# A change to a kernel

A Trainium2 kernel in Tile. Each change is traced through the code before it is run; then its result is given, and at the end why.

## The inputs

From the reference program:

~~~python
kernel_name = 'mk_gnn_resnorm_d1_gnn_r8_62d724'
~~~

The reference program's inputs, by name, type and shape:

~~~text
x: float32 [8192, 256]
src: int32 [131072]
dst: int32 [131072]
edge_attr_64: float32 [131072, 64]
L0_gnn_w_e: float32 [64, 256]
L0_gnn_b_e: float32 [256]
L0_gnn_w1: float32 [256, 256]
L0_gnn_b1: float32 [256]
L0_gnn_w2: float32 [256, 256]
L0_gnn_b2: float32 [256]
L0_gnn_bn1_g: float32 [256]
L0_gnn_bn1_b: float32 [256]
L0_gnn_in_w: float32 [768, 256]
L0_gnn_in_b: float32 [768]
L0_gnn_out_w: float32 [256, 256]
L0_gnn_out_b: float32 [256]
L0_gnn_bn2_g: float32 [256]
L0_gnn_bn2_b: float32 [256]
L0_gnn_m_w1: float32 [256, 512]
L0_gnn_m_b1: float32 [512]
L0_gnn_m_w2: float32 [512, 256]
L0_gnn_m_b2: float32 [256]
L0_gnn_bn3_g: float32 [256]
L0_gnn_bn3_b: float32 [256]
~~~

## The kernel

This version passes the check below.

~~~python
from contextlib import ExitStack
import concourse.bass as bass
import concourse.tile as tile
from concourse import mybir
from concourse.bass import ds
from concourse.masks import make_identity
from concourse._compat import with_exitstack
FP = mybir.dt.float32
I32 = mybir.dt.int32
AF = mybir.ActivationFunctionType
ALU = mybir.AluOpType
AX = mybir.AxisListType
PSUM = bass.MemoryType.PSUM
DRAM = bass.MemoryType.DRAM
PE = mybir.EngineType.PE
P = 128
N, C, E, ED, H, NPG = 8192, 256, 131072, 64, 4, 32
DH = C // H
KC = C // P
BE = 1024
NB = E // BE
NH = 4
WN = P // NH
TJ = BE // NH // P
TB = NH * TJ
NPB = N // NB
WB = 3 * NPB
CH = 512
NCH = N // CH
BPC = NB // NCH
TN = CH // P
GT = P // NPG
NX = 8
ND = 2
AGG_ROWS = N + 2 * P
TE = 8
RS = 1.0 / (1.0 + 1e-5) ** 0.5
LN_EPS = 1e-5
VECS = ["b1", "b2", "bn1_g", "bn1_b", "in_b", "out_b", "bn2_g", "bn2_b", "m_b1", "m_b2", "bn3_g", "bn3_b"]
@with_exitstack
def gnn_kernel(ctx: ExitStack, tc: tile.TileContext, x, src, dst, edge_attr, w, out):
    nc = tc.nc
    const = ctx.enter_context(tc.tile_pool(name="const", bufs=1))
    dram = ctx.enter_context(tc.tile_pool(name="dram", bufs=1, space=DRAM))
    srcd = const.tile([P, ND * NH, TJ], I32, name="srcd")
    nc.sync.dma_start(srcd, src[0 : ND * BE].rearrange("(g p j) -> p g j", p=P, j=TJ))
    ident = const.tile([P, P], FP, name="ident")
    make_identity(nc, ident)
    iota_n = const.tile([P, WB], FP, name="iota_n")
    nc.gpsimd.iota(iota_n, pattern=[[1, WB]], base=0, channel_multiplier=0, allow_small_or_imprecise_dtypes=True)
    iota_p = const.tile([P, 1], FP, name="iota_p")
    nc.gpsimd.iota(iota_p, pattern=[[0, 1]], base=0, channel_multiplier=1, allow_small_or_imprecise_dtypes=True)
    eps_t = const.tile([P, 1], FP, name="eps_t")
    nc.vector.memset(eps_t, LN_EPS)
    xb = dram.tile([N, C], FP, name="xb")
    agg = dram.tile([AGG_ROWS, C], FP, name="agg")
    srci = const.tile([P, NB, TB], I32, name="srci")
    rel = const.tile([P, NB, TB], FP, name="rel")
    wrow = const.tile([P, NB], FP, name="wrow")
    width = const.tile([1, 1], I32, name="width")
    we = const.tile([P, C], FP, name="we")
    be = const.tile([P, C], FP, name="be")
    w1 = const.tile([P, KC, C], FP, name="w1")
    w2 = const.tile([P, KC, C], FP, name="w2")
    mw1 = const.tile([P, KC, 2 * C], FP, name="mw1")
    mw2 = const.tile([P, 2 * KC, C], FP, name="mw2")
    inT = const.tile([P, KC, 3 * C], FP, name="inT")
    outT = const.tile([P, KC, C], FP, name="outT")
    nrows = sum(w[v].shape[0] // P for v in VECS)
    vec = const.tile([P, nrows], FP, name="vec")
    col = {}
    r = 0
    for v in VECS:
        n = w[v].shape[0] // P
        col[v] = (r, n)
        r += n
    def v_(name, i=0, n=1):
        return vec[:, col[name][0] + i : col[name][0] + i + n]
    bd = const.tile([P, TN, H, GT, NPG], FP, name="bd")
    s1 = const.tile([P, KC], FP, name="s1")
    s2 = const.tile([P, KC], FP, name="s2")
    s3 = const.tile([P, KC], FP, name="s3")
    s12 = const.tile([P, KC], FP, name="s12")
    cA = const.tile([P, KC], FP, name="cA")
    c3 = const.tile([P, KC], FP, name="c3")
    fast = ExitStack()
    epool = fast.enter_context(tc.tile_pool(name="edge", bufs=1))
    npool = fast.enter_context(tc.tile_pool(name="node", bufs=1))
    xs_of = {}
    def gather(b):
        xs = epool.tile([P, NH, TJ, C], FP, name="xs", tag="xs", bufs=5)
        for h in range(NH):
            for j in range(TJ):
                idx = srcd[:, b * NH + h, j : j + 1] if b < ND else srci[:, b, h * TJ + j : h * TJ + j + 1]
                nc.gpsimd.indirect_dma_start(
                    out=xs[:, h, j, :],
                    out_offset=None,
                    in_=x if b < NX else xb[:, :],
                    in_offset=bass.IndirectOffsetOnAxis(ap=idx, axis=0),
                )
        xs_of[b] = xs
    ea_of = {}
    def load_edges(b):
        ea = epool.tile([P, NH, TJ * ED], FP, name="ea", tag="ea", bufs=4)
        nc.sync.dma_start(
            ea, edge_attr[b * BE : (b + 1) * BE, :].rearrange("(h p j) d -> p h (j d)", h=NH, j=TJ)
        )
        ea_of[b] = ea
    gather(0)
    load_edges(0)
    gather(1)
    with tc.tile_pool(name="setup", bufs=1) as sp, tc.tile_pool(name="setup_ps", bufs=4, space=PSUM) as sps:
        srci_r = sp.tile([P, BE], I32, name="srci_r", tag="list", bufs=3)
        dsti_r = sp.tile([P, BE], I32, name="dsti_r", tag="list", bufs=3)
        nc.sync.dma_start(srci_r, src.rearrange("(s e) -> s e", s=NB))
        nc.sync.dma_start(dsti_r, dst.rearrange("(s e) -> s e", s=NB))
        nc.scalar.dma_start(be, w["b_e"][None, :].to_broadcast([P, C]))
        for h in range(2):
            nc.scalar.dma_start(we[h * ED : (h + 1) * ED, :], w["w_e"])
        in_r = sp.tile([P, 3 * KC, C], FP, name="in_r")
        out_r = sp.tile([P, KC, C], FP, name="out_r")
        nc.scalar.dma_start(in_r, w["in_w"].rearrange("(o p) c -> p o c", p=P))
        vec_r = sp.tile([nrows, P], FP, name="vec_r")
        for v in VECS:
            r, n = col[v]
            nc.scalar.dma_start(vec_r[r : r + n, :], w[v].rearrange("(r p) -> r p", p=P))
        nc.scalar.dma_start(out_r, w["out_w"].rearrange("(o p) c -> p o c", p=P))
        nc.scalar.dma_start(w1, w["w1"].rearrange("(k p) m -> p k m", p=P))
        nc.scalar.dma_start(w2, w["w2"].rearrange("(k p) m -> p k m", p=P))
        nc.scalar.dma_start(mw1, w["m_w1"].rearrange("(k p) m -> p k m", p=P))
        nc.scalar.dma_start(mw2, w["m_w2"].rearrange("(k p) m -> p k m", p=P))
        load_edges(1)
        srcf = sp.tile([P, NH, P, TJ], FP, name="srcf", tag="list", bufs=3)
        nc.vector.tensor_copy(srcf.rearrange("s h p j -> s (h p j)"), srci_r)
        dstf = sp.tile([P, NH, P, TJ], FP, name="dstf", tag="list", bufs=3)
        nc.vector.tensor_copy(dstf.rearrange("s h p j -> s (h p j)"), dsti_r)
        for h in range(NH):
            ps = sps.tile([P, TJ, NB], FP, name="ps", tag="ps")
            for j in range(TJ):
                nc.tensor.transpose(ps[:, j, :], srcf[:, h, :, j], ident)
            nc.vector.tensor_copy(srci[:, :, h * TJ : (h + 1) * TJ].rearrange("p s j -> p j s"), ps)
        dst3 = dstf.rearrange("s h p j -> s h (p j)")
        lo = sp.tile([P, NH], FP, name="lo")
        hi = sp.tile([P, NH], FP, name="hi")
        nc.vector.tensor_reduce(lo, dst3, AX.X, ALU.min)
        nc.vector.tensor_reduce(hi, dst3, AX.X, ALU.max)
        nc.vector.tensor_sub(dst3, dst3, lo[:, :, None].to_broadcast([P, NH, BE // NH]))
        for h in range(NH):
            ps = sps.tile([P, TJ, NB], FP, name="ps", tag="ps")
            for j in range(TJ):
                nc.tensor.transpose(ps[:, j, :], dstf[:, h, :, j], ident)
            nc.vector.tensor_copy(rel[:, :, h * TJ : (h + 1) * TJ].rearrange("p s j -> p j s"), ps)
        base = sp.tile([P, 1], FP, name="base")
        nc.vector.tensor_scalar(base, iota_p, float(NPB), float(-NPB), ALU.mult, ALU.add)
        over = sp.tile([P, 3, NH], FP, name="over")
        nc.vector.tensor_sub(over[:, 0, :], hi, lo)
        nc.vector.tensor_scalar(over[:, 0, :], over[:, 0, :], float(WN - 1), None, ALU.subtract)
        nc.vector.tensor_scalar(lo, lo, base, None, ALU.subtract)
        nc.vector.tensor_scalar(over[:, 1, :], lo, -1.0, None, ALU.mult)
        nc.vector.tensor_scalar(over[:, 2, :], hi, base, float(WB - 1), ALU.subtract, ALU.subtract)
        worst = sp.tile([P, 1], FP, name="worst")
        nc.vector.tensor_reduce(worst, over.rearrange("p a h -> p (a h)"), AX.X, ALU.max)
        lo2 = sp.tile([P, NH, WN], FP, name="lo2")
        nc.vector.tensor_copy(lo2, lo[:, :, None].to_broadcast([P, NH, WN]))
        iota_w = sp.tile([P, 1], FP, name="iota_w")
        nc.vector.tensor_copy(iota_w, iota_p)
        for h in range(1, NH):
            step = sp.tile([P, 1], FP, name="step", tag="step", bufs=2)
            nc.vector.tensor_scalar(step, iota_p, float(h * WN), float(-WN), ALU.is_ge, ALU.mult)
            nc.vector.tensor_add(iota_w, iota_w, step)
        ps = sps.tile([P, 2, NB], FP, name="ps", tag="ps")
        nc.tensor.transpose(ps[:, 0, :], lo2.rearrange("p h n -> p (h n)"), ident)
        nc.tensor.transpose(ps[:, 1, :], worst.to_broadcast([P, P]), ident)
        nc.vector.tensor_scalar(wrow, ps[:, 0, :], iota_w, None, ALU.add)
        widthf = sp.tile([1, 1], FP, name="widthf")
        nc.vector.tensor_reduce(widthf, ps[0:1, 1, :], AX.X, ALU.max)
        nc.vector.tensor_scalar(widthf, widthf, 0.0, None, ALU.max)
        nc.vector.tensor_copy(width, widthf)
        nc.vector.memset(bd, 0.0)
        for rows, cols, no in ((in_r, inT, 3 * KC), (out_r, outT, KC)):
            for o in range(no):
                ps = sps.tile([P, KC, P], FP, name="ps", tag="ps")
                for k in range(KC):
                    nc.tensor.transpose(ps[:, k, :], rows[:, o, k * P : (k + 1) * P], ident)
                nc.scalar.copy(cols[:, :, o * P : (o + 1) * P], ps)
        ps = sps.tile([P, nrows], FP, name="ps", tag="ps")
        nc.tensor.transpose(ps, vec_r, ident[:nrows, :nrows])
        nc.vector.tensor_copy(vec, ps)
        for s, g in ((s1, "bn1_g"), (s2, "bn2_g"), (s3, "bn3_g")):
            nc.vector.tensor_scalar(s, v_(g, 0, KC), RS, None, ALU.mult)
        nc.vector.tensor_add(s12, s1, s2)
        t1 = sp.tile([P, KC], FP, name="t1")
        t2 = sp.tile([P, KC], FP, name="t2")
        nc.vector.tensor_mul(t1, s1, v_("b2", 0, KC))
        nc.vector.tensor_mul(t2, s2, v_("out_b", 0, KC))
        nc.vector.tensor_add(t1, t1, v_("bn1_b", 0, KC))
        nc.vector.tensor_add(t2, t2, v_("bn2_b", 0, KC))
        nc.vector.tensor_add(cA, t1, t2)
        t3 = sp.tile([P, KC], FP, name="t3")
        nc.vector.tensor_mul(t3, s3, v_("m_b2", 0, KC))
        nc.vector.tensor_add(c3, t3, v_("bn3_b", 0, KC))
        for c in range(NCH):
            tag = ("h1", "y", "zT", "y")[c % 4]
            xp = npool.tile([P, TN, C], FP, name="xp", tag=tag, bufs=2 if tag == "y" else 1)
            rows = slice(c * CH, (c + 1) * CH)
            nc.sync.dma_start(xp, x[rows, :].rearrange("(p t) c -> p t c", p=P))
            nc.vector.tensor_add(xp, xp, be[:, None, :].to_broadcast([P, TN, C]))
            nc.sync.dma_start(xb[rows, :].rearrange("(p t) c -> p t c", p=P), xp)
    def attention(n0, st, pool, bank):
        xn = st["xn"] = pool.tile([P, TN, C], FP, name="xn", tag="xn", bufs=3)
        nc.sync.dma_start(xn, x[ds(n0, CH), :].rearrange("(t p) c -> p t c", p=P))
        xT = st["xT"] = pool.tile([P, KC, CH], FP, name="xT", tag="xT", bufs=3)
        hA = st["hA"] = pool.tile([P, KC, CH], FP, name="hA", tag="hA", bufs=3)
        for k in range(KC):
            ps = bank()
            for t in range(TN):
                nc.tensor.transpose(ps[:, t * P : (t + 1) * P], xn[:, t, k * P : (k + 1) * P], ident)
            nc.scalar.copy(xT[:, k, :], ps)
            nc.scalar.activation(
                hA[:, k, :], xT[:, k, :], AF.Identity, scale=s12[:, k : k + 1], bias=cA[:, k : k + 1]
            )
        yield 0.9
        qk = pool.tile([P, 2 * KC, CH], FP, name="qk", tag="qk")
        for o in range(2 * KC):
            ps = bank()
            for k in range(KC):
                nc.tensor.matmul(
                    ps, inT[:, k, o * P : (o + 1) * P], xT[:, k, :], start=(k == 0), stop=(k == KC - 1)
                )
            nc.scalar.activation(qk[:, o, :], ps, AF.Identity, bias=v_("in_b", o))
            yield 1.7
        vn = pool.tile([P, TN, C], FP, name="vn", tag="vn")
        for t0 in range(0, TN, 2):
            ps = bank()
            for t in range(t0, t0 + 2):
                for k in range(KC):
                    nc.tensor.matmul(
                        ps[:, (t - t0) * C : (t - t0 + 1) * C],
                        xT[:, k, t * P : (t + 1) * P],
                        inT[:, k, 2 * C :],
                        start=(k == 0),
                        stop=(k == KC - 1),
                    )
            nc.vector.tensor_copy(vn[:, t0 : t0 + 2, :].rearrange("p t c -> p (t c)"), ps)
            yield 1.7
        pr = pool.tile([P, TN, H, NPG], FP, name="pr", tag="pr")
        for hh in range(H // 2):
            two = [bank(), bank()]
            for t in range(TN):
                for s in range(2):
                    a = t * P
                    nc.tensor.matmul(
                        two[s][:, a : a + P],
                        qk[s * DH : (s + 1) * DH, hh, a : a + P],
                        qk[s * DH : (s + 1) * DH, KC + hh, a : a + P],
                        start=True,
                        stop=True,
                    )
            for s in range(2):
                ps4 = two[s].rearrange("p (t k) -> p t k", t=TN)
                for g in range(GT):
                    q = slice(g * NPG, (g + 1) * NPG)
                    nc.scalar.copy(pr[q, :, 2 * hh + s, :], ps4[q, :, q])
            yield 0.9
        prf = pr.rearrange("p t h k -> p (t h k)")
        pr3 = pr.rearrange("p t h k -> p (t h) k")
        mx = pool.tile([P, TN * H], FP, name="mx", tag="mx")
        nc.vector.tensor_reduce(mx, pr3, AX.X, ALU.max)
        nc.vector.tensor_sub(pr3, pr3, mx[:, :, None].to_broadcast([P, TN * H, NPG]))
        nc.scalar.activation(prf, prf, AF.Exp, scale=1.0 / DH**0.5)
        sm = pool.tile([P, TN * H], FP, name="sm", tag="sm")
        nc.vector.tensor_reduce(sm, pr3, AX.X, ALU.add)
        nc.vector.reciprocal(sm, sm)
        nc.vector.tensor_mul(pr3, pr3, sm[:, :, None].to_broadcast([P, TN * H, NPG]))
        for g in range(GT):
            q = slice(g * NPG, (g + 1) * NPG)
            nc.vector.transpose(bd[q, :, :, g, :].rearrange("p t h q -> p (t h) q"), pr3[q])
        yield 0.0
        oT = pool.tile([P, KC, CH], FP, name="oT", tag="oT")
        for k in range(KC):
            ps = bank()
            for t in range(TN):
                for s in range(2):
                    h = 2 * k + s
                    nc.tensor.matmul(
                        ps[s * DH : (s + 1) * DH, t * P : (t + 1) * P],
                        vn[:, t, h * DH : (h + 1) * DH],
                        bd[:, t, h].rearrange("p g q -> p (g q)"),
                        start=True,
                        stop=True,
                    )
            nc.scalar.activation(oT[:, k, :], ps, AF.Identity, bias=v_("in_b", 2 * KC + k))
            yield 0.9
        for o in range(KC):
            ps = bank()
            for k in range(KC):
                nc.tensor.matmul(
                    ps, outT[:, k, o * P : (o + 1) * P], oT[:, k, :], start=(k == 0), stop=(k == KC - 1)
                )
            nc.vector.scalar_tensor_tensor(
                hA[:, o, :], ps, s2[:, o : o + 1], hA[:, o, :], op0=ALU.mult, op1=ALU.add
            )
            yield 1.7
    def dense(n0, st, pool, bank):
        xn, tT, hA = st["xn"], st["xT"], st["hA"]
        def layer(wt, nk, o, act):
            ps = bank()
            for k in range(nk):
                nc.tensor.matmul(
                    ps, wt[:, k, o * P : (o + 1) * P], act[:, k, :], start=(k == 0), stop=(k == nk - 1)
                )
            return ps
        h1 = pool.tile([P, KC, CH], FP, name="h1", tag="h1")
        for o in range(KC):
            nc.scalar.activation(h1[:, o, :], layer(w1, KC, o, tT), AF.Relu, bias=v_("b1", o))
            yield 1.7
        for o in range(KC):
            nc.vector.scalar_tensor_tensor(
                hA[:, o, :], layer(w2, KC, o, h1), s1[:, o : o + 1], hA[:, o, :], op0=ALU.mult, op1=ALU.add
            )
            yield 1.7
        m1 = pool.tile([P, 2 * KC, CH], FP, name="m1", tag="m1")
        for o in range(2 * KC):
            nc.scalar.activation(m1[:, o, :], layer(mw1, KC, o, hA), AF.Relu, bias=v_("m_b1", o))
            yield 1.7
        zT = pool.tile([P, KC, CH], FP, name="zT", tag="zT")
        for o in range(KC):
            nc.scalar.activation(
                zT[:, o, :], hA[:, o, :], AF.Identity, scale=s3[:, o : o + 1], bias=c3[:, o : o + 1]
            )
        for o in range(KC):
            nc.vector.scalar_tensor_tensor(
                zT[:, o, :], layer(mw2, 2 * KC, o, m1), s3[:, o : o + 1], zT[:, o, :], op0=ALU.mult, op1=ALU.add
            )
            yield 3.4
        y = pool.tile([P, TN, C], FP, name="y", tag="y", bufs=2)
        st6 = pool.tile([P, TN, 6], FP, name="st", tag="st")
        mv = pool.tile([P, TN, 2], FP, name="mv", tag="mv")
        for t2 in range(0, TN, 2):
            ps = bank()
            for t in range(2):
                for k in range(KC):
                    nc.tensor.transpose(
                        ps[:, t * C + k * P : t * C + (k + 1) * P],
                        zT[:, k, (t2 + t) * P : (t2 + t + 1) * P],
                        ident,
                    )
            nc.vector.tensor_add(y[:, t2 : t2 + 2, :], ps.rearrange("p (t c) -> p t c", t=2), xn[:, t2 : t2 + 2, :])
        for t in range(TN):
            nc.vector.bn_stats(st6[:, t, :], y[:, t, :])
            nc.vector.bn_aggr(mv[:, t, :], st6[:, t, :])
        rstd = pool.tile([P, TN], FP, name="rstd", tag="rstd")
        nc.scalar.activation(rstd, mv[:, :, 1], AF.Sqrt, bias=eps_t)
        nc.vector.reciprocal(rstd, rstd)
        for t in range(TN):
            nc.vector.tensor_scalar(
                y[:, t, :], y[:, t, :], mv[:, t, 0:1], rstd[:, t : t + 1], ALU.subtract, ALU.mult
            )
        nc.sync.dma_start(out[ds(n0, CH), :].rearrange("(t p) c -> p t c", p=P), y)
        yield 0.9
    pps = fast.enter_context(tc.tile_pool(name="fast_ps", bufs=1, space=PSUM))
    chunk = [{} for _ in range(NCH)]
    def bank():
        return pps.tile([P, CH], FP, name="at", tag="at", bufs=2)
    eaT_of, ws_of, l2_of = {}, {}, {}
    def edge_transpose(b):
        ea = ea_of.pop(b)
        tp = pps.tile([P, TB // 2, P], FP, name="tp", tag="sm", bufs=1)
        for u in range(TB // 2):
            h, jj = divmod(u, TJ // 2)
            nc.tensor.transpose(tp[:, u, :], ea[:, h, jj * P : (jj + 1) * P], ident)
        eaT = epool.tile([P, TB // 2, P], FP, name="eaT", tag="eaT", bufs=2)
        nc.scalar.copy(eaT, tp)
        eaT_of[b] = eaT
    def edge_products(b):
        eaT, xs = eaT_of.pop(b), xs_of[b]
        for h in range(0, NH, 2):
            pe = [pps.tile([P, 2, C], FP, name=f"pe{i}", tag=f"pe{i}", bufs=2) for i in range(2)]
            for u in range(2):
                for i in range(2):
                    rows = slice(i * ED, (i + 1) * ED)
                    nc.tensor.matmul(pe[i][:, u, :], eaT[rows, h + u, :], we[rows, :], start=True, stop=True)
            for i in range(2):
                half = xs[:, h : h + 2, i, :]
                nc.vector.tensor_add(half, pe[i], half)
                if b < NX:
                    nc.vector.tensor_add(half, half, be[:, None, :].to_broadcast([P, 2, C]))
            nc.scalar.activation(xs[:, h : h + 2], xs[:, h : h + 2], AF.Relu)
    def edge_sums(b):
        xs = xs_of.pop(b)
        oh = epool.tile([P, TB, WN], FP, name="oh", tag="oh", bufs=2)
        nc.vector.tensor_tensor(
            oh,
            iota_n[:, None, :WN].to_broadcast([P, TB, WN]),
            rel[:, b, :, None].to_broadcast([P, TB, WN]),
            ALU.is_equal,
        )
        pw = pps.tile([P, C], FP, name="pw", tag="sm", bufs=1)
        for j in range(TJ):
            for h in range(NH):
                nc.tensor.matmul(
                    pw[h * WN : (h + 1) * WN, :], oh[:, h * TJ + j, :], xs[:, h, j, :],
                    start=(j == 0), stop=(j == TJ - 1),
                )
        ws = epool.tile([P, C], FP, name="ws", tag="ws", bufs=2)
        nc.scalar.copy(ws, pw)
        ws_of[b] = ws
    def edge_place(b):
        i, odd = divmod(b, 2)
        ws = ws_of.pop(b)
        oh2 = epool.tile([P, WB], FP, name="oh2", tag="oh2", bufs=2)
        nc.vector.tensor_scalar(oh2, iota_n, wrow[:, b : b + 1], None, ALU.is_equal)
        if not odd:
            l2_of[i] = pps.tile([P, KC, 4 * NPB], FP, name="l2", tag="l2", bufs=1)
        l2 = l2_of[i]
        for k in range(KC):
            nc.tensor.matmul(
                l2[:, k, odd * NPB : odd * NPB + WB], ws[:, k * P : (k + 1) * P], oh2,
                start=(not odd and k == 0), stop=bool(odd), skip_group_check=True,
            )
        if odd:
            n = 2 * i * NPB - NPB
            for c in range(max(n, 0) // CH, (min(n + 4 * NPB, N) - 1) // CH + 1):
                a, z = max(n, c * CH), min(n + 4 * NPB, (c + 1) * CH)
                xT = chunk[c]["xT"][:, :, a - c * CH : z - c * CH]
                nc.vector.tensor_add(xT, l2[:, :, a - n : z - n], xT)
    class Work:
        def __init__(self):
            self.gens, self.owed = [], 0.0
        def add(self, *gens):
            self.gens += gens
        def run(self, us):
            self.owed += us
            while self.gens and self.owed > 0:
                g = self.gens.pop(0)
                t = next(g, None)
                if t is not None:
                    self.owed -= t
                    self.gens.append(g)
            if not self.gens:
                self.owed = min(self.owed, 0.0)
    work = Work()
    PER = 39.0 / BPC
    with tc.manual_schedule(engines={PE}):
        for c in range(2):
            for _ in attention(c * CH, chunk[c], npool, bank):
                pass
        edge_transpose(0)
        for b in range(NB + 1):
            if b + 2 < NB:
                load_edges(b + 2)
                gather(b + 2)
            if b % BPC == 3:
                c = b // BPC
                if c + 1 < NCH and c >= 1:
                    work.add(attention((c + 1) * CH, chunk[c + 1], npool, bank))
                if c >= 1:
                    work.add(dense((c - 1) * CH, chunk[c - 1], npool, bank))
            if b + 1 < NB:
                edge_transpose(b + 1)
            if b < NB:
                edge_products(b)
            work.run(PER / 2)
            if b >= 1:
                edge_sums(b - 1)
            work.run(PER / 2)
            if b >= 1:
                edge_place(b - 1)
        work.run(1e9)
        for _ in dense((NCH - 1) * CH, chunk[NCH - 1], npool, bank):
            pass
    fast.close()
    wide = nc.values_load(width[0:1, 0:1])
    with tc.If(wide > 0):
        with tc.tile_pool(name="gen", bufs=1) as pool, tc.tile_pool(name="gen_ps", bufs=1, space=PSUM) as ps_pool:
            iota_g = pool.tile([P, P], FP, name="iota_g")
            nc.vector.tensor_copy(iota_g, iota_n[:, :P])
            before = pool.tile([P, P], FP, name="before")
            nc.vector.tensor_scalar(before, iota_g, iota_p, None, ALU.is_lt)
            spare = pool.tile([P, 1], FP, name="spare")
            nc.vector.tensor_scalar(spare, iota_p, float(AGG_ROWS - P), None, ALU.add)
            zeros = pool.tile([P, C], FP, name="zeros")
            nc.vector.memset(zeros, 0.0)
            nc.sync.dma_start(
                agg.rearrange("(p r) c -> p r c", p=P), zeros[:, None, :].to_broadcast([P, AGG_ROWS // P, C])
            )
            with tc.For_i(0, E, P * TE) as e0:
                ea = pool.tile([P, TE, ED], FP, name="gea")
                nc.sync.dma_start(ea, edge_attr[ds(e0, P * TE), :].rearrange("(p j) d -> p j d", j=TE))
                si = pool.tile([P, TE], I32, name="gsi")
                nc.sync.dma_start(si, src[ds(e0, P * TE)].rearrange("(p j) -> p j", j=TE))
                di = pool.tile([P, TE], I32, name="gdi")
                nc.sync.dma_start(di, dst[ds(e0, P * TE)].rearrange("(p j) -> p j", j=TE))
                df = pool.tile([P, TE], FP, name="gdf")
                nc.vector.tensor_copy(df, di)
                xs = pool.tile([P, TE, C], FP, name="gxs")
                for j in range(TE):
                    nc.gpsimd.indirect_dma_start(
                        out=xs[:, j, :],
                        out_offset=None,
                        in_=xb[:, :],
                        in_offset=bass.IndirectOffsetOnAxis(ap=si[:, j : j + 1], axis=0),
                    )
                for j in range(TE):
                    tp = ps_pool.tile([ED, P], FP, name="gtp", bufs=1)
                    nc.tensor.transpose(tp, ea[:, j, :], ident)
                    et = pool.tile([ED, P], FP, name="get", bufs=2)
                    nc.scalar.copy(et, tp)
                    pe = ps_pool.tile([P, C], FP, name="gpe", bufs=2)
                    nc.tensor.matmul(pe, et, we[:ED, :], start=True, stop=True)
                    msg = pool.tile([P, C], FP, name="gmsg", bufs=2)
                    nc.vector.tensor_add(msg, pe, xs[:, j, :])
                    nc.scalar.activation(msg, msg, AF.Relu)
                    d = df[:, j : j + 1]
                    pt = ps_pool.tile([P, P], FP, name="gpt", bufs=1)
                    nc.tensor.transpose(pt, d.to_broadcast([P, P]), ident)
                    same = pool.tile([P, P], FP, name="gsame", bufs=2)
                    nc.vector.tensor_scalar(same, pt, d, None, ALU.is_equal)
                    pw = ps_pool.tile([P, C], FP, name="gpw", bufs=2)
                    nc.tensor.matmul(pw, same, msg, start=True, stop=True)
                    ws = pool.tile([P, C], FP, name="gws", bufs=2)
                    nc.vector.tensor_copy(ws, pw)
                    dup = pool.tile([P, 4], FP, name="gdup", bufs=2)
                    scr = pool.tile([P, P], FP, name="gscr", bufs=2)
                    nc.vector.scalar_tensor_tensor(
                        scr, same, 1.0, before, op0=ALU.mult, op1=ALU.mult, accum_out=dup[:, 0:1]
                    )
                    nc.vector.tensor_scalar(dup[:, 1:2], dup[:, 0:1], 0.0, None, ALU.is_gt)
                    nc.vector.tensor_sub(dup[:, 2:3], spare, d)
                    nc.vector.tensor_mul(dup[:, 3:4], dup[:, 1:2], dup[:, 2:3])
                    wi = pool.tile([P, 1], I32, name="gwi", bufs=2)
                    nc.vector.tensor_add(wi, dup[:, 3:4], d)
                    nc.gpsimd.indirect_dma_start(
                        out=agg[:, :],
                        out_offset=bass.IndirectOffsetOnAxis(ap=wi[:, :1], axis=0),
                        in_=ws,
                        in_offset=None,
                        compute_op=ALU.add,
                    )
        with tc.tile_pool(name="gfin", bufs=1) as pool, tc.tile_pool(name="gfin_ps", bufs=1, space=PSUM) as ps_pool:
            def gbank():
                return ps_pool.tile([P, CH], FP, name="gat", tag="gat", bufs=4)
            with tc.For_i(0, N, CH) as n0:
                st = {}
                for _ in attention(n0, st, pool, gbank):
                    pass
                tn = pool.tile([P, TN, C], FP, name="tn")
                nc.sync.dma_start(tn, agg[ds(n0, CH), :].rearrange("(t p) c -> p t c", p=P))
                for k in range(KC):
                    ps = gbank()
                    for t in range(TN):
                        nc.tensor.transpose(ps[:, t * P : (t + 1) * P], tn[:, t, k * P : (k + 1) * P], ident)
                    nc.vector.tensor_add(st["xT"][:, k, :], ps, st["xT"][:, k, :])
                for _ in dense(n0, st, pool, gbank):
                    pass
_WEIGHTS = ["w_e", "b_e", "w1", "b1", "w2", "b2", "bn1_g", "bn1_b", "in_w", "in_b", "out_w", "out_b",
            "bn2_g", "bn2_b", "m_w1", "m_b1", "m_w2", "m_b2", "bn3_g", "bn3_b"]
_INS = ["x", "src", "dst", "edge_attr_64"] + [f"L0_gnn_{n}" for n in _WEIGHTS]
def kernel(**inputs):
    import numpy as _np
    import concourse.bacc as _bacc
    from concourse.bass_utils import run_bass_kernel_spmd as _run
    nc = _bacc.Bacc("TRN2", target_bir_lowering=False, num_devices=1)
    arrays, args = {}, {}
    for name in _INS:
        a = _np.ascontiguousarray(inputs[name])
        arrays[f"in_{name}_dram"] = a
        args[name] = nc.dram_tensor(
            f"in_{name}_dram", a.shape, mybir.dt.from_np(a.dtype), kind="ExternalInput"
        ).ap()
    out = nc.dram_tensor("out_0_dram", (N, C), FP, kind="ExternalOutput").ap()
    with tile.TileContext(nc) as tc:
        gnn_kernel(
            tc, args["x"], args["src"], args["dst"], args["edge_attr_64"],
            {n: args[f"L0_gnn_{n}"] for n in _WEIGHTS}, out,
        )
    r = _run(nc, [arrays], core_ids=[0])
    return r.results[0]["out_0_dram"]
~~~

## The check

Each version is built for the chip and then run in the instruction-level simulator with its race detector on. The run must end, and the outputs must be finite and agree with the reference within bounds. A version can fail by a data race, a semaphore race, a deadlock, NaN or inf, wrong values, a read of memory that it has not written, or a refusal by the build. The simulator fills memory that was never written with NaN and refuses most reads of bytes that still belong to an earlier tile. Tile gives a tile its slot at its first write; tiles of one tag take their slots in the order in which the code first writes them, while other ready work may be reordered; a deadlock over slots is found when the kernel is built. The race detector takes semaphore waits and drains, with what follows from them, as order. Queue order serves between TensorE's matmuls and transposes, except in the row-tile case below; on another engine it does not order a compute instruction's write after an earlier compute instruction's read, whatever the distance. It also counts as data races, when nothing orders them, two engines on one PSUM bank and 32-partition quadrant, reads included; two matmuls from different row tiles of one tiling mode into one bank and quadrant; and two Pool instructions in which different Q7 cores both read or both write the same 16 partitions, the cores being counted from each operand's start partition. A wait on an engine's compute instruction covers its earlier compute instructions. Most reads of SBUF or PSUM bytes last written under another tensor's name are refused, padding included.

## Change 1, to the kernel above

~~~diff
--- before.py
+++ after.py
@@ -1,4 +1,5 @@
 from contextlib import ExitStack
+from itertools import chain
 import concourse.bass as bass
 import concourse.tile as tile
 from concourse import mybir
@@ -24,13 +25,14 @@
 TJ = BE // NH // P
 TB = NH * TJ
 NPB = N // NB
-WB = 3 * NPB
+WB = 160
+WL = 48
 CH = 512
 NCH = N // CH
 BPC = NB // NCH
 TN = CH // P
 GT = P // NPG
-NX = 8
+NX = 13
 ND = 2
 AGG_ROWS = N + 2 * P
 TE = 8
@@ -88,7 +90,7 @@
     npool = fast.enter_context(tc.tile_pool(name="node", bufs=1))
     xs_of = {}
     def gather(b):
-        xs = epool.tile([P, NH, TJ, C], FP, name="xs", tag="xs", bufs=5)
+        xs = epool.tile([P, NH, TJ, C], FP, name="xs", tag="xs", bufs=6)
         for h in range(NH):
             for j in range(TJ):
                 idx = srcd[:, b * NH + h, j : j + 1] if b < ND else srci[:, b, h * TJ + j : h * TJ + j + 1]
@@ -110,15 +112,15 @@
     load_edges(0)
     gather(1)
     with tc.tile_pool(name="setup", bufs=1) as sp, tc.tile_pool(name="setup_ps", bufs=4, space=PSUM) as sps:
-        srci_r = sp.tile([P, BE], I32, name="srci_r", tag="list", bufs=3)
-        dsti_r = sp.tile([P, BE], I32, name="dsti_r", tag="list", bufs=3)
+        srci_r = npool.tile([P, BE], I32, name="srci_r", tag="y", bufs=2)
+        dsti_r = npool.tile([P, BE], I32, name="dsti_r", tag="y", bufs=2)
         nc.sync.dma_start(srci_r, src.rearrange("(s e) -> s e", s=NB))
         nc.sync.dma_start(dsti_r, dst.rearrange("(s e) -> s e", s=NB))
         nc.scalar.dma_start(be, w["b_e"][None, :].to_broadcast([P, C]))
         for h in range(2):
             nc.scalar.dma_start(we[h * ED : (h + 1) * ED, :], w["w_e"])
-        in_r = sp.tile([P, 3 * KC, C], FP, name="in_r")
-        out_r = sp.tile([P, KC, C], FP, name="out_r")
+        in_r = npool.tile([P, 3 * KC, C], FP, name="in_r", tag="m1")
+        out_r = npool.tile([P, KC, C], FP, name="out_r", tag="h1")
         nc.scalar.dma_start(in_r, w["in_w"].rearrange("(o p) c -> p o c", p=P))
         vec_r = sp.tile([nrows, P], FP, name="vec_r")
         for v in VECS:
@@ -130,9 +132,9 @@
         nc.scalar.dma_start(mw1, w["m_w1"].rearrange("(k p) m -> p k m", p=P))
         nc.scalar.dma_start(mw2, w["m_w2"].rearrange("(k p) m -> p k m", p=P))
         load_edges(1)
-        srcf = sp.tile([P, NH, P, TJ], FP, name="srcf", tag="list", bufs=3)
+        srcf = npool.tile([P, NH, P, TJ], FP, name="srcf", tag="zT")
         nc.vector.tensor_copy(srcf.rearrange("s h p j -> s (h p j)"), srci_r)
-        dstf = sp.tile([P, NH, P, TJ], FP, name="dstf", tag="list", bufs=3)
+        dstf = npool.tile([P, NH, P, TJ], FP, name="dstf", tag="y", bufs=2)
         nc.vector.tensor_copy(dstf.rearrange("s h p j -> s (h p j)"), dsti_r)
         for h in range(NH):
             ps = sps.tile([P, TJ, NB], FP, name="ps", tag="ps")
@@ -151,7 +153,7 @@
                 nc.tensor.transpose(ps[:, j, :], dstf[:, h, :, j], ident)
             nc.vector.tensor_copy(rel[:, :, h * TJ : (h + 1) * TJ].rearrange("p s j -> p j s"), ps)
         base = sp.tile([P, 1], FP, name="base")
-        nc.vector.tensor_scalar(base, iota_p, float(NPB), float(-NPB), ALU.mult, ALU.add)
+        nc.vector.tensor_scalar(base, iota_p, float(NPB), float(-WL), ALU.mult, ALU.add)
         over = sp.tile([P, 3, NH], FP, name="over")
         nc.vector.tensor_sub(over[:, 0, :], hi, lo)
         nc.vector.tensor_scalar(over[:, 0, :], over[:, 0, :], float(WN - 1), None, ALU.subtract)
@@ -199,18 +201,11 @@
         t3 = sp.tile([P, KC], FP, name="t3")
         nc.vector.tensor_mul(t3, s3, v_("m_b2", 0, KC))
         nc.vector.tensor_add(c3, t3, v_("bn3_b", 0, KC))
-        for c in range(NCH):
-            tag = ("h1", "y", "zT", "y")[c % 4]
-            xp = npool.tile([P, TN, C], FP, name="xp", tag=tag, bufs=2 if tag == "y" else 1)
-            rows = slice(c * CH, (c + 1) * CH)
-            nc.sync.dma_start(xp, x[rows, :].rearrange("(p t) c -> p t c", p=P))
-            nc.vector.tensor_add(xp, xp, be[:, None, :].to_broadcast([P, TN, C]))
-            nc.sync.dma_start(xb[rows, :].rearrange("(p t) c -> p t c", p=P), xp)
     def attention(n0, st, pool, bank):
-        xn = st["xn"] = pool.tile([P, TN, C], FP, name="xn", tag="xn", bufs=3)
+        xn = st["xn"] = pool.tile([P, TN, C], FP, name="xn", tag="xn", bufs=4)
         nc.sync.dma_start(xn, x[ds(n0, CH), :].rearrange("(t p) c -> p t c", p=P))
-        xT = st["xT"] = pool.tile([P, KC, CH], FP, name="xT", tag="xT", bufs=3)
-        hA = st["hA"] = pool.tile([P, KC, CH], FP, name="hA", tag="hA", bufs=3)
+        xT = st["xT"] = pool.tile([P, KC, CH], FP, name="xT", tag="xT", bufs=4)
+        hA = st["hA"] = pool.tile([P, KC, CH], FP, name="hA", tag="hA", bufs=4)
         for k in range(KC):
             ps = bank()
             for t in range(TN):
@@ -301,29 +296,31 @@
                 hA[:, o, :], ps, s2[:, o : o + 1], hA[:, o, :], op0=ALU.mult, op1=ALU.add
             )
             yield 1.7
-    def dense(n0, st, pool, bank):
-        xn, tT, hA = st["xn"], st["xT"], st["hA"]
+    def dense(n0, st, pool, bank, t_a=0, t_z=TN):
+        nt = t_z - t_a
+        cs, ts, part = slice(t_a * P, t_z * P), slice(t_a, t_z), nt / TN
+        xn, tT, hA = st["xn"][:, ts, :], st["xT"][:, :, cs], st["hA"][:, :, cs]
         def layer(wt, nk, o, act):
-            ps = bank()
+            ps = bank()[:, : nt * P]
             for k in range(nk):
                 nc.tensor.matmul(
                     ps, wt[:, k, o * P : (o + 1) * P], act[:, k, :], start=(k == 0), stop=(k == nk - 1)
                 )
             return ps
-        h1 = pool.tile([P, KC, CH], FP, name="h1", tag="h1")
+        h1 = pool.tile([P, KC, CH], FP, name="h1", tag="h1")[:, :, : nt * P]
         for o in range(KC):
             nc.scalar.activation(h1[:, o, :], layer(w1, KC, o, tT), AF.Relu, bias=v_("b1", o))
-            yield 1.7
+            yield 1.7 * part
         for o in range(KC):
             nc.vector.scalar_tensor_tensor(
                 hA[:, o, :], layer(w2, KC, o, h1), s1[:, o : o + 1], hA[:, o, :], op0=ALU.mult, op1=ALU.add
             )
-            yield 1.7
-        m1 = pool.tile([P, 2 * KC, CH], FP, name="m1", tag="m1")
+            yield 1.7 * part
+        m1 = pool.tile([P, 2 * KC, CH], FP, name="m1", tag="m1")[:, :, : nt * P]
         for o in range(2 * KC):
             nc.scalar.activation(m1[:, o, :], layer(mw1, KC, o, hA), AF.Relu, bias=v_("m_b1", o))
-            yield 1.7
-        zT = pool.tile([P, KC, CH], FP, name="zT", tag="zT")
+            yield 1.7 * part
+        zT = pool.tile([P, KC, CH], FP, name="zT", tag="zT")[:, :, : nt * P]
         for o in range(KC):
             nc.scalar.activation(
                 zT[:, o, :], hA[:, o, :], AF.Identity, scale=s3[:, o : o + 1], bias=c3[:, o : o + 1]
@@ -332,32 +329,31 @@
             nc.vector.scalar_tensor_tensor(
                 zT[:, o, :], layer(mw2, 2 * KC, o, m1), s3[:, o : o + 1], zT[:, o, :], op0=ALU.mult, op1=ALU.add
             )
-            yield 3.4
-        y = pool.tile([P, TN, C], FP, name="y", tag="y", bufs=2)
+            yield 3.4 * part
+        y = pool.tile([P, TN, C], FP, name="y", tag="y", bufs=2)[:, :nt, :]
         st6 = pool.tile([P, TN, 6], FP, name="st", tag="st")
         mv = pool.tile([P, TN, 2], FP, name="mv", tag="mv")
-        for t2 in range(0, TN, 2):
-            ps = bank()
-            for t in range(2):
+        for t2 in range(0, nt, 2):
+            n2 = min(2, nt - t2)
+            ps = bank()[:, : n2 * C].rearrange("p (t c) -> p t c", t=n2)
+            for t in range(n2):
                 for k in range(KC):
                     nc.tensor.transpose(
-                        ps[:, t * C + k * P : t * C + (k + 1) * P],
-                        zT[:, k, (t2 + t) * P : (t2 + t + 1) * P],
-                        ident,
-                    )
-            nc.vector.tensor_add(y[:, t2 : t2 + 2, :], ps.rearrange("p (t c) -> p t c", t=2), xn[:, t2 : t2 + 2, :])
-        for t in range(TN):
+                        ps[:, t, k * P : (k + 1) * P], zT[:, k, (t2 + t) * P : (t2 + t + 1) * P], ident
+                    )
+            nc.vector.tensor_add(y[:, t2 : t2 + n2, :], ps, xn[:, t2 : t2 + n2, :])
+        for t in range(nt):
             nc.vector.bn_stats(st6[:, t, :], y[:, t, :])
             nc.vector.bn_aggr(mv[:, t, :], st6[:, t, :])
         rstd = pool.tile([P, TN], FP, name="rstd", tag="rstd")
-        nc.scalar.activation(rstd, mv[:, :, 1], AF.Sqrt, bias=eps_t)
-        nc.vector.reciprocal(rstd, rstd)
-        for t in range(TN):
+        nc.scalar.activation(rstd[:, :nt], mv[:, :nt, 1], AF.Sqrt, bias=eps_t)
+        nc.vector.reciprocal(rstd[:, :nt], rstd[:, :nt])
+        for t in range(nt):
             nc.vector.tensor_scalar(
                 y[:, t, :], y[:, t, :], mv[:, t, 0:1], rstd[:, t : t + 1], ALU.subtract, ALU.mult
             )
-        nc.sync.dma_start(out[ds(n0, CH), :].rearrange("(t p) c -> p t c", p=P), y)
-        yield 0.9
+        nc.sync.dma_start(out[ds(n0 + t_a * P, nt * P), :].rearrange("(t p) c -> p t c", p=P), y)
+        yield 0.9 * part
     pps = fast.enter_context(tc.tile_pool(name="fast_ps", bufs=1, space=PSUM))
     chunk = [{} for _ in range(NCH)]
     def bank():
@@ -406,24 +402,36 @@
         nc.scalar.copy(ws, pw)
         ws_of[b] = ws
     def edge_place(b):
-        i, odd = divmod(b, 2)
+        alone = b >= NB - 2
+        odd = 0 if alone else b % 2
         ws = ws_of.pop(b)
         oh2 = epool.tile([P, WB], FP, name="oh2", tag="oh2", bufs=2)
         nc.vector.tensor_scalar(oh2, iota_n, wrow[:, b : b + 1], None, ALU.is_equal)
         if not odd:
-            l2_of[i] = pps.tile([P, KC, 4 * NPB], FP, name="l2", tag="l2", bufs=1)
-        l2 = l2_of[i]
+            l2_of[0] = pps.tile([P, KC, NPB + WB], FP, name="l2", tag="l2", bufs=1)
+        l2 = l2_of[0]
         for k in range(KC):
             nc.tensor.matmul(
                 l2[:, k, odd * NPB : odd * NPB + WB], ws[:, k * P : (k + 1) * P], oh2,
-                start=(not odd and k == 0), stop=bool(odd), skip_group_check=True,
-            )
-        if odd:
-            n = 2 * i * NPB - NPB
-            for c in range(max(n, 0) // CH, (min(n + 4 * NPB, N) - 1) // CH + 1):
-                a, z = max(n, c * CH), min(n + 4 * NPB, (c + 1) * CH)
+                start=(not odd and k == 0), stop=bool(odd or alone), skip_group_check=True,
+            )
+        if odd or alone:
+            n = (b - odd) * NPB - WL
+            end = n + odd * NPB + WB
+            for c in range(max(n, 0) // CH, (min(end, N) - 1) // CH + 1):
+                a, z = max(n, c * CH), min(end, (c + 1) * CH)
                 xT = chunk[c]["xT"][:, :, a - c * CH : z - c * CH]
                 nc.vector.tensor_add(xT, l2[:, :, a - n : z - n], xT)
+    xp_of = {}
+    def copy_x(i):
+        for c in range(2 * i - 2, 2 * i):
+            if c >= 0:
+                nc.sync.dma_start(xb[c * CH : (c + 1) * CH, :].rearrange("(p t) c -> p t c", p=P), xp_of.pop(c))
+        for c in range(2 * i, min(2 * i + 2, NCH)):
+            tag = ("h1", "y", "zT", "y")[c % 4]
+            xp = xp_of[c] = npool.tile([P, TN, C], FP, name="xp", tag=tag, bufs=2 if tag == "y" else 1)
+            nc.sync.dma_start(xp, x[c * CH : (c + 1) * CH, :].rearrange("(p t) c -> p t c", p=P))
+            nc.vector.tensor_add(xp, xp, be[:, None, :].to_broadcast([P, TN, C]))
     class Work:
         def __init__(self):
             self.gens, self.owed = [], 0.0
@@ -442,20 +450,23 @@
     work = Work()
     PER = 39.0 / BPC
     with tc.manual_schedule(engines={PE}):
-        for c in range(2):
-            for _ in attention(c * CH, chunk[c], npool, bank):
-                pass
+        first = [attention(c * CH, chunk[c], npool, bank) for c in range(2)]
+        for g in first:
+            next(g)
+        work.add(chain(*first))
         edge_transpose(0)
         for b in range(NB + 1):
             if b + 2 < NB:
                 load_edges(b + 2)
+            if b <= NCH // 2:
+                copy_x(b)
+            if b + 2 < NB:
                 gather(b + 2)
-            if b % BPC == 3:
-                c = b // BPC
-                if c + 1 < NCH and c >= 1:
-                    work.add(attention((c + 1) * CH, chunk[c + 1], npool, bank))
-                if c >= 1:
-                    work.add(dense((c - 1) * CH, chunk[c - 1], npool, bank))
+            c, at = divmod(b, BPC)
+            if at == 0 and 1 <= c < NCH - 1:
+                work.add(attention((c + 1) * CH, chunk[c + 1], npool, bank))
+            if at == 3 and 1 <= c < NCH:
+                work.add(dense((c - 1) * CH, chunk[c - 1], npool, bank))
             if b + 1 < NB:
                 edge_transpose(b + 1)
             if b < NB:
@@ -463,12 +474,16 @@
             work.run(PER / 2)
             if b >= 1:
                 edge_sums(b - 1)
-            work.run(PER / 2)
+            if b < NB:
+                work.run(PER / 2)
             if b >= 1:
                 edge_place(b - 1)
+            if b == NB - 2:
+                work.add(dense((NCH - 1) * CH, chunk[NCH - 1], npool, bank, 0, 2))
+            if b == NB - 1:
+                work.add(dense((NCH - 1) * CH, chunk[NCH - 1], npool, bank, 2, 3))
+        work.add(dense((NCH - 1) * CH, chunk[NCH - 1], npool, bank, 3, 4))
         work.run(1e9)
-        for _ in dense((NCH - 1) * CH, chunk[NCH - 1], npool, bank):
-            pass
     fast.close()
     wide = nc.values_load(width[0:1, 0:1])
     with tc.If(wide > 0):
~~~

### Trace

1. The diff, hunk by hunk.
   - `chain` is imported. `WB` goes 192→160, `WL = 48` is new, `NX` 8→13.
   - `xs` bufs 5→6.
   - `srci_r`, `dsti_r`, `dstf` move to node tag `y`, `srcf` to `zT`, `in_r` to `m1`, `out_r` to `h1`.
   - `base` uses `-WL`. The `xb` loop leaves setup and becomes `copy_x`.
   - `xn`, `xT`, `hA` bufs 3→4.
   - `dense` takes `t_a, t_z` and works on column slices; the tags `h1`, `m1`, `zT`, `y` keep their bufs.
   - `edge_place` gets `alone`, and `l2` becomes `[P, 2, 224]`.
   - The main loop runs the first two attentions as background work, moves the add points, and splits `dense` of chunk 15 into three generators.

2. Space. Added: `xs` 8192 B, plus three node tags at 4096 B each, 20480 B in all. Removed from setup: the list 12288, `in_r` 6144, `out_r` 2048, also 20480 B. `iota_n` and `oh2` shrink. PSUM holds at 2, sm 1, pe0 2, pe1 2, l2 1, which is 8 banks. No growth.

3. Borrowed setup slots. Does `dstf` wait for ever in `y`? It needs `srci_r` released, whose only reader, the `srcf` copy, comes earlier. `xp` for c=1 needs `dsti_r` free, and c=3 needs `dstf`, whose readers are setup transposes. All precede it, so this closes.

4. `xb`. `copy_x(i)` stores chunks 2i-2 and 2i-1 and loads 2i and 2i+1; i=8 stores 14 and 15. The first `xb` gather is `gather(13)`, called at b=11, after every store in code order. `edge_products` adds `be` for b<13, matching raw `x` rows. The general path reads `xb` after all of it.

5. `l2`. One k plane is 224 columns, two are 1792 B, inside one 2 KiB bank. The even block starts at k=0, which by the Trainium skill's PSUM page clears the bits of the whole bank. k=1 then overwrites; the odd block adds on 64..159 and overwrites 160..223. All columns read are written. For `alone` blocks only 0..159 is written, and `end = n + 160` reads no more. b=127 has n=8080 and stops at 8192, 112 columns.

6. Could `edge_place` add into `xT` before attention has read it? Attention 0 needs six 1.7 steps for qk and vn, 10.2. Supply by the end of iteration 1 is 9.75; after five steps 8.5 is spent, so the sixth runs. The first addition is at iteration 2. Chunk 1 needs 17.2+10.2=27.4 against 39 before iteration 8. Attention c+1 enters at 8c and is touched at 8c+8. This closes.

7. Are the columns of chunk 15 complete for each part? After block 125, later windows begin at 126·64−48=8016, column 336; part 0..255 is final. After block 126 the next begins at 8080, column 400; part 256..383 is final. The last part follows block 127. Closed.

8. Slots of `xT`: at 8c the chunks c−2..c+1 may be live, four of them, with four slots. `dense(c-3)` entered 13 iterations earlier, about 63 units, and is finished.

9. Can two `dense` generators overlap on `h1`, which has one slot? Steps of `dense`: 0,1 write h1; 2,3 read it; 4–7 write m1; 8,9 read it; 10 finishes. Cost is 21.3 whole. From b=8 to 119 supply is 112·4.875=546, demand 14·18.1+14·21.3=551.6. The 5.6 left drains in iterations 120–121, and an empty queue resets `owed` to 0 by 123.

10. The tail, with half-runs of 2.4375. `dense(14)` enters at 123. By iteration 126 supply is 19.5; steps 0–9 have spent 20.4, so `owed` is −0.9. Part A (0,2) enters. Iteration 127: 1.5375, `dense(14)` step 10 leaves 0.6375, A0 (0.85) leaves −0.2125. Second half: 2.225, `dense(14)` ends, A1, A2, A3 leave −0.325. Part B (2,3) enters. Iteration 128: 2.1125, A4 leaves 1.2625, B0 (0.425) leaves 0.8375, A5 leaves −0.0125. The run stops with the queue [B, A]. The second half is skipped by `if b < NB`. Part C enters: [B, A, C].

11. `work.run(1e9)` then emits B1, A6, C0, B2, A7, C1, B3. B's `h1` is written in B0 and B1 and read by the matmuls of B2 and B3. C's `h1` is first written by the activation after C0, so it needs B's `h1` slot, which is free only after the matmul of B3. Does that wait hurt? C0's result sits in one `at` bank until that activation. B2 and A7 pass through the other bank, freed by VectorE and by the `m1` activation. A's `m1` was already allocated in A4, so A7 can drain.

12. C1 then takes the second `at` bank. Its activation also writes C's `h1`, which has no slot. B3 now calls `bank()`: tag `at`, `bufs=2`, both held by C0 and C1. B3's matmul waits for a bank; both banks wait for C's `h1`; C's `h1` waits for B's release; B's release waits for B3. The tiles of tag `at` are first written in code order and PE is on a manual schedule, so B3 cannot precede C1. The cycle closes. Could an activation be reordered out of it? No: the wait is for a slot, and the reader that frees it is B3 itself.

13. Remaining places. `m1`: B4 comes after A8 and before A9; B4 holds one bank while A9 takes the other, so that one alone would clear. `zT` has a similar short overlap. The sliced operands keep dim 0 at 128 partitions, and `rstd[:, :nt]` and `mv[:, :nt, 1]` are written before they are read.

14. Weighing. Numerics, coverage, space and `xb` ordering hold. The slot cycle among parts B and C of `dense` for chunk 15 follows from constants alone, not from input data, and it is found when the kernel is built, before any value exists. The margin at A5 is thin (−0.0125), but the sums are exact enough to keep its sign. The forecast is a deadlock over `h1` and `at`.

Verdict before the run: it deadlocks (chance of passing: 6 in 100).

### Result

The version deadlocked.

~~~text
DeadlockException: Deadlock detected!
Tile h1_12627 (needed by I-12631, InstActivation from kernel.py::312) is waiting for a slot of tag 'h1' (without tag= or offset=, a tile's tag is its name) of pool 'node' (bufs=1); all of that tag's slots are held by h1_12591.
Tile zT_12720 (needed by I-12721, InstActivation from kernel.py::325) is waiting for a slot of tag 'zT' (without tag= or offset=, a tile's tag is its name) of pool 'node' (bufs=1); all of that tag's slots are held by zT_12648.
Tile at_12644 (needed by I-12645, InstMatmult from kernel.py::306) is waiting for a slot of tag 'at' (without tag= or offset=, a tile's tag is its name) of pool 'fast_ps' (bufs=2); all of that tag's slots are held by at_12628, at_12640.
If the tiles on a line above must be live at the same time, raise bufs= for their tag or give some of them another tag.
  line 587, in kernel: with tile.TileContext(nc) as tc:
~~~

## Trying a fix

Steps 11 and 12 found it: h1_12627 is C's, h1_12591 B's; at_12628 and at_12640 belong to C0 and C1, at_12644 to B3. A8 and B8 own zT_12648 and zT_12720, stalled behind B3. C must enter only after A and B have been emitted.

~~~diff
--- before.py
+++ after.py
@@ -483,4 +483,5 @@
             if b == NB - 1:
                 work.add(dense((NCH - 1) * CH, chunk[NCH - 1], npool, bank, 2, 3))
+        work.run(1e9)
         work.add(dense((NCH - 1) * CH, chunk[NCH - 1], npool, bank, 3, 4))
         work.run(1e9)
~~~

The added run empties the queue, so every reader of B's h1 and zT is emitted before C0; `owed` returns to 0. Parts A and B still alternate: B4 waits for A's m1 with one bank held, A9 uses the other and frees m1, and B8 follows A10. No space is added. The remaining risk is a race or wrong value in the moved setup or xb stores that the build failure hid. Chance of passing: 87 in 100.

The patched version passed the check.

The pass confirms that C, entered after A and B are drained, no longer meets B over h1 and the banks; it was not run on a chip. The cure gives up C's interleaving with A and B on TensorE. "C must enter only after A and B have been emitted" is too strong: A and B themselves alternate safely once staggered. Their stagger still rests on `owed`; draining A before adding B would mend that too.

## Why change 1 failed

The rule is Tile's slot rule, from the check's text and the message: a tile waits until its tag has a free slot, and tiles of one tag are first written in code order. `manual_schedule(engines={PE})` fixes the order of the matmuls between them. In the original kernel the last `dense` covered the whole chunk as one generator and ran alone after `work.run(1e9)`, so no second part could ask for its slots.

On a chip. The build stops while the instructions are being ordered, so no program exists and nothing reaches a chip.

The trace in hindsight. The forecast before the first run was right, by the true cause. Steps 10 to 12 decided it: −0.9, 1.5375, −0.325, 2.1125 and −0.0125 all recount, and the order B1, A6, C0, B2, A7, C1, B3 fits the printed ids. The totals 551.6 and 546 in step 9 hold too.

Step 3 is false in "whose readers are setup transposes": `dstf` is also read, through `dst3`, by two `tensor_reduce` and a `tensor_sub`; they too precede `xp`, so its conclusion stands.

Step 13 tested `m1` only for B4 against A9. C4 and C5 would take both banks before B7, while B's `m1` is read in B8 and B9: a second such cycle, not run, and absent from the patched version, where C4 follows B9. A7's bank being free, while C0's activation waits, settles that activations were reordered.

To carry over. When generators whose tiles share tags are interleaved under a fixed TensorE order, write out the step order for any moment at which more of them need a tag than it has slots, and check whether the later one's blocked steps hold every slot of another tag, such as the banks of `at`, that the earlier one still needs up to its last read.
